# A change to a kernel

A Trainium2 kernel in raw Bass. Each change is traced through the code before it is run; then its result is given, and at the end why.

## The inputs

The reference program's inputs, by name, type and shape:

~~~text
x: float32 [3125, 16]
src: int32 [100000]
dst: int32 [100000]
edge_attr_16: float32 [100000, 16]
edge_attr_8: float32 [100000, 8]
edge_type_8: int32 [100000]
node_vec1: float32 [3125, 1]
L0_gnn_W1: float32 [16, 256]
L0_gnn_b1: float32 [256]
L0_gnn_W2: float32 [256, 256]
L0_gnn_b2: float32 [256]
L0_gnn_root: float32 [16, 16]
L0_gnn_bias: float32 [16]
L0_gnn_gamma: float32 [16]
L0_gnn_beta: float32 [16]
L1_gnn_W_msg_tp: float32 [16, 8, 16]
L1_gnn_W_msg_lin: float32 [16, 16]
L1_gnn_W_upd_tp: float32 [16, 16, 16]
L1_gnn_W_upd_lin: float32 [16, 16]
L2_gnn_W1: float32 [8, 16, 16]
L2_gnn_root1: float32 [16, 16]
L2_gnn_b1: float32 [16]
L2_gnn_W2: float32 [8, 16, 16]
L2_gnn_root2: float32 [16, 16]
L2_gnn_b2: float32 [16]
~~~

## The kernel

This version passes the check below. Parts that the changes do not touch are left out, as marked.

~~~python
import numpy as np
import concourse.bass as bass
from concourse import mybir
from contextlib import ExitStack
ALU = mybir.AluOpType
ACT = mybir.ActivationFunctionType
AX = mybir.AxisListType
F32 = mybir.dt.float32
BF16 = mybir.dt.bfloat16
F16 = mybir.dt.float16
I32 = mybir.dt.int32
I8 = mybir.dt.int8
N_NODES, F, RELATIONS = 3125, 16, 8
EP, T = 125, 8
E = 100000
TILES = E // EP
CHUNKS = TILES // T
PAIRS = CHUNKS // 2
NEAR_OF = {"l0": (0, 0), "l1": (3, 3), "l2a": (4, 4), "l2b": (4, 4), "l3": (4, 4)}
NEARS = 4
NEAR1 = max(NEAR_OF["l1"])
NEAR_PHASES = ("l1", "l2a", "l2b", "l3")
LO = 8
LOCAL = 32
NP = -(-N_NODES // LOCAL)
GROUPS = LOCAL // LO
SLOTS = NP * LOCAL
HI = SLOTS // LO
FULL = N_NODES // LOCAL
REST = N_NODES - FULL * LOCAL
HID = F * F
PART = 3 * F
W = LO * F
ROW1 = F + RELATIONS
BLOCK = 25
NEAR_NP = N_NODES // BLOCK
NEAR_LO = (BLOCK + 1) // 2
KEYS = NEARS + NEAR1
WIDE_LO = 128 // RELATIONS
WIDE_GROUPS = LOCAL // WIDE_LO
WIDE_HI = SLOTS // WIDE_LO
SRC_KEY, SRC_HI, SRC_LO, DST_HI, DST_LO, DST_WIDE_HI, DST_KEY, TYPE, FIELDS = range(9)
EPS = 1e-5
def build(nc, A, out):
    with ExitStack() as ctx:
        def sb(name, shape, dt=F32):
            return ctx.enter_context(nc.sbuf_tensor(name, shape, dt))
        def sem(name):
            return ctx.enter_context(nc.semaphore(name))
        events = {}
        def ev(name):
            if name not in events:
                events[name] = sem(name)
            return events[name]
# ... lines 55 to 61 left out
        near_rows_d = {"l1": nc.dram_tensor("node_rows_l1", [SLOTS, ROW1], F32).ap(),
                       "l2a": nc.dram_tensor("node_rows_l2a", [SLOTS, F], F32).ap(),
                       "l2b": nc.dram_tensor("node_rows_l2b", [SLOTS, F], F32).ap(),
                       "l3": table3}
        SCALAR_TILES = {"l0": 0, "l1": 5, "l2a": 4, "l2b": 4, "l3": 4}
        ident = sb("ident", [128, 128])
        ident16 = sb("ident16", [128, 128], BF16)
        count_hi = sb("count_hi", [EP, HI], F16)
        count_key = sb("count_key", [EP, WIDE_LO * RELATIONS])
        valid = sb("valid", [NP, LOCAL])
        part_of_row = sb("part_of_row", [128, 3])
        ones = sb("ones", [128, NP])
        w1 = sb("w1", [128, HID])
# ... lines 75 to 79 left out
        w2 = sb("w2", [128, 2, HID])
        b1 = sb("b1", [128, 2])
        SQUARE = ("b2", "root", "lin", "upd_lin", "root1", "root2")
        bd = {k: sb(f"bd_{k}", [128, W]) for k in SQUARE}
        on_diagonal = sb("on_diagonal", [128, LO])
        repeated = {k: sb(f"repeated_{k}", [128, F]) for k in ("b2", "root")}
# ... lines 86 to 89 left out
        rows16 = sb("rows16", [NP, 5, F])
# ... lines 91 to 115 left out
        src, dst, typ, work, work2 = (room[:, i * TILES:(i + 1) * TILES].bitcast(I32) for i in range(5))
# ... lines 117 to 138 left out
        near_key_rows = sb("near_key_rows", [CHUNKS, KEYS * EP], F16)
        near_key = sb("near_key", [NEAR_NP, 2, NEARS * EP], F16)
        near_bits = sb("near_bits", [EP, CHUNKS, KEYS], I32)
        near_bits_now = sb("near_bits_now", [EP, 2, NEARS], I32)
        bit_of_byte = sb("bit_of_byte", [EP, 3], I32)
        node_key_int = sb("node_key_int", [NEAR_NP, 2], I32)
# ... lines 145 to 151 stand in the diff
        node_parts1 = reuse(3 * BLOCK * ROW1 // 2).bitcast(BF16).rearrange("p (k w) -> p k w", k=3)
# ... lines 153 to 168 stand in the diff
        rest = sb("rest", [EP, T, F])
        parts = sb("parts", [EP, 2, T, PART], BF16)
        is_lo = sb("is_lo", [EP, 2, T, LO])
        is_type = sb("is_type", [EP, T, RELATIONS])
        mask = sb("mask", [EP, 2, T, LO, F], BF16)
        key_mask = sb("key_mask", [EP, 2, T, WIDE_LO * RELATIONS], BF16)
        distances = sb("distances", [EP, max(T * WIDE_HI, max(SCALAR_TILES.values()) * HI)], BF16)
# ... lines 176 to 181 stand in the diff
        acc = ctx.enter_context(nc.psum_tensor("acc", [128, HI], F32))
        counts = ctx.enter_context(nc.psum_tensor("counts", [128, HI], F32))
        eaT_ps = ctx.enter_context(nc.psum_tensor("eaT_ps", [128, T, EP + 1], BF16))
        rows_ps = ctx.enter_context(nc.psum_tensor("rows_ps", [128, 3, 512], F32))
        bank = [rows_ps[:, i, :] for i in range(3)] + [ctx.enter_context(nc.psum_tensor(f"bank{i}", [128, 512], F32)) for i in (3, 4)]
        turned_ps = eaT_ps[:].rearrange("p t e -> p (t e)").bitcast(F32)
        near_rows_ps = {"l1": rows_ps[0:EP, :, 0:NEAR_LO * ROW1].rearrange("p t (a f) -> p t a f", f=ROW1)}
        for ph in ("l2a", "l2b", "l3"):
            near_rows_ps[ph] = rows_ps[0:EP, 0:2].rearrange("p b (h n) -> p (b h) n", h=2)[:, :, 0:NEAR_LO * F].rearrange(
                "p t (a f) -> p t a f", f=F)
        MESSAGE_BANK = (4, 3)
        PHASES = ("l0", "l1", "l2a", "l2b", "l3")
        S = {}
        for ph in PHASES:
# ... lines 196 to 218 left out
        near_key_in = [sem(f"near_keys_in{s}") for s in range(2)]
# ... lines 220 to 224 left out
        near_picked = sem("near_rows_ready")
        near_outers = sem("near_outer_ready")
# ... lines 227 to 232 stand in the diff
            return CHUNKS * NEAR_PHASES.index(ph)
        def keys_of(ph, s):
            end = KEYS if ph == "l1" else NEARS
            return slice(end - NEAR_OF[ph][s], end)
# ... lines 237 to 264 left out
        def later(chunk, n):
            return not isinstance(chunk, int) or chunk >= n
# ... lines 267 to 280 left out
        def near_chunks(eng, body):
            for chunk in range(2):
                body(chunk, 0, chunk)
            with eng.Fori(1, PAIRS - 2) as pair:
                for s in range(2):
                    body(2 * pair + s, pair, s)
            for chunk in range(CHUNKS - 4, CHUNKS):
# ... lines 288 to 328 stand in the diff
            blocks = {"lin": A["L1_gnn_W_msg_lin"], "upd_lin": A["L1_gnn_W_upd_lin"],
                      "root1": A["L2_gnn_root1"], "root2": A["L2_gnn_root2"]}
            def later_copies(lo):
                rows = slice(lo * F, (lo + 1) * F)
                for k in ("lin", "upd_lin", "root1", "root2"):
                    sp.dma_start(bd[k][rows, rows], blocks[k]).then_inc(ev("diagonals_in"), 16)
                sp.dma_start(bd["msg"][rows, lo, :],
                             A["L1_gnn_W_msg_tp"].rearrange("i j h -> i (j h)")).then_inc(ev("diagonals_in"), 16)
                sp.dma_start(bd["upd"][rows, lo, :].rearrange("h (i k) -> h i k", k=F),
                             A["L1_gnn_W_upd_tp"].rearrange("i h k -> h i k")).then_inc(ev("diagonals_in"), 16)
                for k, w in (("rel1", "L2_gnn_W1"), ("rel2", "L2_gnn_W2")):
                    sp.dma_start(bd[k][rows, lo, :, :], A[w].rearrange("r i o -> i r o")).then_inc(ev("diagonals_in"), 16)
            def load_numbers(ph, chunk, pair, s):
                if later(chunk, 2):
                    sp.wait_ge(S[ph]["rows_in"][s], 16 * far(ph, s) * pair)
                if ph in rows_d:
                    rows = rows_d[ph][:, bass.ds(chunk, 1), :]
# ... lines 346 to 357 stand in the diff
            def pass_near_nodes(ph, rows, into):
                sp.dma_start(near_rows_d[ph].rearrange("(p l) f -> p (l f)", p=NP), rows).then_inc(ev(f"{ph}_nodes_out"), 16)
# ... lines 360 to 362 left out
                load_near_nodes(ph, into)
            def stream_near(ph):
                def body(chunk, pair, s):
# ... lines 366 to 370 left out
                    sp.dma_start(fields[:, s].rearrange("p k t -> p (k t)"),
                                 meta_d[:, bass.ds(chunk, 1), :].rearrange("p c n -> p (c n)")).then_inc(fields_in[s], 16)
                    if ph == "l1":
                        sp.dma_start(ea8[:, s].rearrange("p t f -> p (t f)"),
                                     ea8_d[:, bass.ds(chunk, 1), :].rearrange("p c n -> p (c n)")).then_inc(ea8_in[s], 16)
# ... lines 376 to 378 left out
            def stream_l0():
                ph = "l0"
                def body(chunk, pair, s):
                    if later(chunk, 2):
                        load_numbers(ph, chunk, pair, s)
                        sp.wait_ge(ea_split, 2 * (chunk - 2) + 1)
                        load_ea(chunk, s)
                    if later(chunk, 2):
                        sp.wait_ge(distances_ready, before(ph) + chunk - 1)
                        sp.wait_ge(S[ph]["step"], done(ph, FIELDS_READ[ph], chunk - 2))
                        sp.sem_inc(ev("chunks_begun"), 1)
                    sp.dma_start(fields[:, s].rearrange("p k t -> p (k t)"),
                                 meta_d[:, bass.ds(chunk, 1), :].rearrange("p c n -> p (c n)")).then_inc(fields_in[s], 16)
                for chunk in range(2 + LO):
# ... lines 393 to 400 stand in the diff
                                sp.dma_start(relations[:, i, :],
# ... lines 402 to 408 stand in the diff
                        later_copies(chunk - 2)
                with sp.Fori((2 + LO) // 2, PAIRS) as pair:
# ... lines 411 to 415 left out
            def store_quarters(ph, stage, where):
                n = stage.shape[1] // GROUPS
# ... lines 418 to 425 stand in the diff
            store_fields(slice(0, 4))
            sp.wait_ge(ev("fields_stored"), 16)
# ... lines 428 to 448 left out
            sp.wait_ge(ev("stored"), 16 * len(as_nodes))
        @block.gpsimd
        def _(pool):
# ... lines 452 to 455 left out
            pool.iota(node_key_int[:], pattern=[[1, 2]], base=0, channel_multiplier=2).then_inc(ev("node_keys_set"), 1)
# ... lines 457 to 472 left out
        def _(pe):
            def add_chunk(ph, chunk, s, tiles=range(T), first=False, last=False):
                for t in tiles:
                    for k in range(3):
                        mm = pe.matmul(acc[:, :], stationary[:, s, k, t, :, :].rearrange("p a b -> p (a b)"),
                                       one_hot[:, s, t, :], start=first and t == 0 and k == 0,
                                       stop=last and t == T - 1 and k == 2)
                    if ph == "l0":
                        mm = pe.matmul(counts[:, 0:WIDE_HI], key_mask[:, s, t, :], wide_one_hot[:, s, t, :],
                                       start=first and t == 0, stop=last and t == T - 1)
                    if ph == "l1":
                        mm = pe.matmul(counts[:, :], mask[:, s, t, :, :].rearrange("p a b -> p (a b)"), one_hot[:, s, t, :],
                                       start=first and t == 0, stop=last and t == T - 1)
                if T - 1 in tiles:
                    mm.then_inc(added, 1)
            def turn_h(name):
                pe.wait_ge(h_ready, turn(name))
                for c in range(GROUPS):
                    mm = pe.transpose(bank[0][:, c * NP:(c + 1) * NP], h[:, c * LO:(c + 1) * LO, :].rearrange("p l f -> p (l f)"),
                                      ident[0:NP, 0:NP])
                mm.then_inc(h_turned, 1)
                pe.wait_ge(hT_ready, turn(name))
            def times(name, into, w):
                for c in range(GROUPS):
                    mm = pe.matmul(into[0:NP, c * W:(c + 1) * W], hT[:, c, :], bd[w][:, :], start=True, stop=True)
                mm.then_inc(ev(name), 1)
# ... lines 499 to 505 left out
            def turn_back(ph, source=None, ready=None):
                pe.wait_ge(ev(ready or f"{ph}_aggT"), 1)
                for c in range(GROUPS):
                    mm = pe.transpose(bank[1][0:NP, c * W:(c + 1) * W], (source or aggT)[:, :, c], ident[:, :])
                mm.then_inc(ev(f"{ph}_agg"), 1)
            pe.wait_ge(ev("ident_in"), 16)
            turn_h("l0")
# ... lines 513 to 524 stand in the diff
            pe.matmul(counts[:, 0:WIDE_HI], zero_stationary, zero_moving[:, 0:WIDE_HI], start=True, stop=False)
            def turn_ea(chunk, s):
                pe.wait_ge(ea_copied, 3 * (chunk + 1))
                if later(chunk, 1):
                    pe.wait_ge(eaT_ready, chunk)
                for t in range(T):
                    mm = pe.transpose(eaT_ps[:, t, 0:EP],
                                      stack[:, s, t, :, :].rearrange("p a b -> p (a b)"), ident16[0:EP, 0:EP])
                mm.then_inc(ea_turned, 1)
# ... lines 534 to 541 left out
            def edge_weights(chunk):
                pe.wait_ge(h1_ready, 4 * chunk + 4)
                for q in range(T // 2):
                    if q >= 2 or later(chunk, 1):
                        pe.wait_ge(w_used, 4 * chunk + q - 1)
                    for j in range(2):
                        t = 2 * q + j
                        for half in range(2):
                            mm = pe.matmul(bank[2 + q % 2][0:EP, j * HID:(j + 1) * HID],
                                           h1T[:, half, t * EP:(t + 1) * EP], w2[:, half, :],
                                           start=half == 0, stop=half == 1)
                    mm.then_inc(w_made, 1)
            def l0(chunk, pair, s, last):
# ... lines 555 to 568 left out
                hidden(chunk, 2)
                hidden(chunk, 3)
                part_of_sums(5, T)
# ... lines 572 to 577 stand in the diff
                    for n in (CHUNKS - 2, CHUNKS - 1):
                        pe.wait_ge(operands, before("l0") + n + 1)
                        pe.wait_ge(scalar_hot, before("l0") + n + 1)
                        add_chunk("l0", n, n % 2, last=n == CHUNKS - 1)
# ... lines 582 to 584 left out
            for k in ("mean", "var"):
                pe.wait_ge(ev(f"bn_{k}_in"), 1)
                pe.matmul(bank[0][0:NP, 0:F], ones[0:NP, :], chan[:, :], start=True, stop=True).then_inc(ev(f"bn_{k}_sum"), 1)
            pe.wait_ge(ev("cntT_ready"), 1)
            for c in range(WIDE_GROUPS):
# ... lines 590 to 596 stand in the diff
                if ph == "l3" and later(chunk, 1):
                    pe.wait_ge(ev("l3_near_placed"), chunk)
                parts_of, f = (node_parts1[0:NEAR_NP], ROW1) if ph == "l1" else (node_parts[:], F)
                for t in range(NEAR_OF[ph][s]):
                    for g, (first, end) in enumerate(((0, NEAR_LO), (NEAR_LO, BLOCK))):
                        for k in range(3):
                            mm = pe.matmul(near_rows_ps[ph][:, t, 0:end - first, :].rearrange("p a f -> p (a f)"),
                                           near_one_hot[:, g, t * EP:(t + 1) * EP],
                                           parts_of[:, k, first * f:end * f], start=g == 0 and k == 0, stop=g == 1 and k == 2)
                mm.then_inc(near_gathered, 1)
            def near_turn(ph, chunk, s):
                pe.wait_ge(near_outers, chunks_before(ph) + chunk + 1)
                for t in range(NEAR_OF[ph][s]):
                    mm = pe.transpose(turned_ps[:, t * EP:(t + 1) * EP],
                                      near_outer[:, t, :, :].rearrange("p r f -> p (r f)"), ident[0:EP, 0:EP])
                mm.then_inc(near_turned, 1)
            def near_messages(ph, chunk, s):
                pe.wait_ge(near_copied, chunks_before(ph) + chunk + 1)
                weights = message_weights[:, :] if ph == "l1" else relations[:, "ab".index(ph[2]), :]
                for t in range(NEAR_OF[ph][s]):
                    mm = pe.matmul(bank[MESSAGE_BANK[s]][0:EP, t * F:(t + 1) * F], near_outerT[:, t * EP:(t + 1) * EP],
                                   weights, start=True, stop=True)
                mm.then_inc(near_done, 1)
# ... lines 620 to 651 left out
            for c in range(GROUPS):
                mm = pe.transpose(bank[4][0:NP, c * W:(c + 1) * W], degT[:, :, c], ident[:, :])
# ... lines 654 to 676 left out
        def _(act):
# ... lines 678 to 688 left out
                tiles = list(enumerate(range(T - (T if ph == "l0" else SCALAR_TILES[ph]), T)))
# ... lines 690 to 699 left out
            def hi_one_hots(ph, chunk, s, reused):
# ... lines 701 to 703 left out
                into = wide_one_hot[:, s] if ph == "l0" else one_hot[:, s, T - SCALAR_TILES[ph]:T, :]
                into = into.rearrange("p t n -> p (t n)")
                act.activation(into, distances[:, 0:into.shape[1]], ACT.Relu, scale=-1.0, bias=ones[0:EP, 0:1]).then_inc(scalar_hot, 1)
            def turned(name):
                act.wait_ge(h_turned, turn(name))
                act.copy(hT[:].rearrange("p a b -> p (a b)"), bank[0][:, 0:HI]).then_inc(hT_ready, 1)
# ... lines 710 to 724 left out
            act.wait_ge(ev("edges_in"), 48)
            act.copy(fields_all[:, :, TYPE, :].bitcast(F32), typ[:].rearrange("p (c t) -> p c t", t=T)
                     ).then_inc(ev("fields_converted"), 1)
# ... lines 728 to 736 stand in the diff
            def spread(chunk, pair, s, k):
                if k == 0:
                    act.wait_ge(ea_in[s], 16 * (pair + 1))
                    if later(chunk, 2):
# ... lines 741 to 745 left out
                act.copy(stack[:, s, :, 3 * k:3 * k + n, :],
                         source[:, :, None, :].to_broadcast([EP, T, n, F])).then_inc(ea_copied, 1)
            for k in range(3):
                spread(0, 0, 0, k)
            def l0(chunk, pair, s, last):
                act.wait_ge(ea_turned, chunk + 1)
                act.copy(eaT[:].rearrange("p (t e) -> p t e", t=T), eaT_ps[:, :, 0:EP]).then_inc(eaT_ready, 1)
                for g in range(4):
                    act.wait_ge(h1_made, 4 * chunk + g + 1)
                    half, side = g % 2, g // 2
                    act.activation(h1T[:, half, side * 4 * EP:(side + 1) * 4 * EP], bank[g % 2][:, 0:4 * EP], ACT.Relu,
# ... lines 757 to 762 stand in the diff
                hi_distances("l0", chunk, pair, s)
                if not last:
                    spread(chunk + 1, pair + s, 1 - s, 1)
# ... lines 766 to 771 stand in the diff
            standard("ln1")
            turned("l1")
            relation_rows("l1", stage1)
            standard("in_degree")
            def silus(chunk, s):
                scale = float(1.0 / np.float32(np.sqrt(F * RELATIONS)))
                act.wait_ge(near_done, chunks_before("l1") + chunk + 1)
# ... lines 779 to 783 left out
            def near_copy(ph, chunk, s):
                act.wait_ge(near_turned, chunks_before(ph) + chunk + 1)
                if later(chunk, 1):
                    act.wait_ge(near_done, chunks_before(ph) + chunk)
                act.copy(near_outerT[:, 0:NEAR_OF[ph][s] * EP], turned_ps[:, 0:NEAR_OF[ph][s] * EP]).then_inc(near_copied, 1)
            def near_bits_of(ph, chunk, s):
                if later(chunk, 2) or ph != "l1":
                    act.wait_ge(near_picked, chunks_before(ph) + chunk - 1)
                bits = near_bits[:, bass.ds(chunk, 1), keys_of(ph, s)].rearrange("p c k -> p (c k)")
                act.copy(near_bits_now[:, s, 0:NEAR_OF[ph][s]].bitcast(I8), bits.bitcast(I8)).then_inc(near_bits_in, 1)
            def near_place(chunk, s):
                act.wait_ge(near_picked, chunks_before("l3") + chunk + 1)
                act.copy(gathered2[:, s, far("l3", s):T, :], near_rows_ps["l3"][:, 0:NEAR_OF["l3"][s], 0, :]).then_inc(ev("l3_near_placed"), 1)
# ... lines 797 to 849 left out
        def _(dve):
            chained = sem("vector_chain")
            count = [0]
            def link(ins, event=None, value=1):
                if event:
                    signal = ev(event) if isinstance(event, str) else event
                    ins.then_inc(signal, 1)
                    dve.wait_ge(signal, value)
                    return
                count[0] += 1
                ins.then_inc(chained, 1)
                dve.wait_ge(chained, count[0])
# ... lines 862 to 878 left out
            def inverse_root(name, into):
                link(dve.tensor_scalar(stat[:], stat[:], 1.0, None, ALU.max), f"{name}_var")
                dve.wait_ge(ev(f"{name}_std"), 1)
                link(dve.reciprocal(into[:], stat2[:]))
            def flat(t):
                return t[:].rearrange("p l f -> p (l f)")
# ... lines 885 to 912 stand in the diff
                                  repeated[k][:, None, :].to_broadcast([128, LO, F]), ALU.mult).then_inc(ev("l0_diagonals"), 1)
            dve.wait_ge(ev("edges_in"), 48)
            def by_chunk(v):
                return v[:].rearrange("p (c t) -> p c t", t=T)
            for v, k, shift, low in ((src, SRC_HI, 3, 0), (src, SRC_LO, 0, LO - 1), (dst, DST_HI, 3, 0), (dst, DST_LO, 0, LO - 1)):
                dve.tensor_scalar(fields_all[:, :, k, :], by_chunk(v), low or shift, None,
                                  ALU.bitwise_and if low else ALU.logical_shift_right).then_inc(ev("field_made"), 1)
            dve.tensor_copy(stage0[:, :, 0:F], h[:])
            dve.wait_ge(ev("l0_b2_made"), 1)
            dve.tensor_copy(stage0[:, :, F:2 * F], bank[1][0:NP, :].rearrange("p (l f) -> p l f", f=F)).then_inc(ev("l0_stage_ready"), 1)
            dve.tensor_scalar(fields_all[:, :, DST_WIDE_HI, :], by_chunk(dst), 4, None,
                              ALU.logical_shift_right).then_inc(ev("field_made"), 1)
            link(dve.tensor_scalar(work2[:], dst[:], WIDE_LO - 1, None, ALU.bitwise_and))
            link(dve.tensor_scalar(work[:], work2[:], 3, None, ALU.logical_shift_left))
            dve.tensor_tensor(fields_all[:, :, DST_KEY, :], by_chunk(work), by_chunk(typ), ALU.bitwise_or).then_inc(ev("field_made"), 1)
# ... lines 928 to 930 left out
            dve.wait_ge(ev("ident_in"), 16)
            dve.tensor_copy(ident16[:], ident[:]).then_inc(ev("ident16_made"), 1)
            def split_ea(chunk, s, k):
                source, into = ((ea[:, s], ea_rest), (ea_rest[:], ea_rest2))[k]
                dve.wait_ge(ea_copied, 3 * chunk + k + 1)
                dve.tensor_tensor(into[:], source, stack[:, s, :, 3 * k, :], ALU.subtract).then_inc(ea_split, 1)
            split_ea(0, 0, 0)
            dve.wait_ge(ev("w1_in"), 64)
            dve.wait_ge(ev("consts_in"), 64)
# ... lines 940 to 943 left out
            link(dve.tensor_tensor(w1_lo[:], w1_rest[:], w1_mid[:], ALU.subtract))
            link(dve.tensor_scalar(w1_rest[:], w1_hi[:], part_of_row[:, 0:1], None, ALU.mult))
            link(dve.scalar_tensor_tensor(w1[:], w1_mid[:], part_of_row[:, 1:2], w1_rest[:], ALU.mult, ALU.add))
            dve.scalar_tensor_tensor(w1_stack[:], w1_lo[:], part_of_row[:, 2:3], w1[:], ALU.mult, ALU.add).then_inc(ev("w1_stacked"), 1)
            dve.wait_ge(ev("rows16_in"), 80)
# ... lines 949 to 954 stand in the diff
                return fields[:, s, k, t:t + 1].bitcast(F32)
            def matches(into, counted, s, k, n):
                return dve.tensor_tensor(into, counted[:, None, 0:n].to_broadcast([EP, T, n]),
                                         fields[:, s, k, :].bitcast(F32)[:, :, None].to_broadcast([EP, T, n]), ALU.is_equal)
            count_lo = count_key[:, 0:LO]
# ... lines 960 to 993 left out
            def l0(chunk, pair, s, last):
                st = Steps("l0", chunk, s)
# ... lines 996 to 998 left out
                def multiply(q):
# ... lines 1000 to 1002 left out
                    dve.tensor_tensor(product[:, q % 2], bank[2 + q % 2][0:EP, :].rearrange("p (t i o) -> p t i o", t=2, i=F),
                                      gathered0[:, s, 2 * q:2 * q + 2, 0:F][:, :, :, None].to_broadcast([EP, 2, F, F]),
                                      ALU.mult).then_inc(w_used, 1)
# ... lines 1006 to 1019 left out
                st.mark(dve.tensor_tensor(msg[:, s], raw[:, s], gathered0[:, s, :, F:2 * F], ALU.add))
                one_hots("l0", s, (1,))
# ... lines 1022 to 1027 stand in the diff
                part = [into[:, k, :] for k in range(3)]
                link(dve.tensor_copy(part[0], source))
                link(dve.tensor_tensor(left, source, part[0], ALU.subtract))
                link(dve.tensor_copy(part[1], left))
                link(dve.tensor_tensor(part[2], left, part[1], ALU.subtract), event)
            def near_types(ph, chunk, s):
                n = NEAR_OF[ph][s]
                number = near_type[:, bass.ds(chunk, 1), :].rearrange("p c j -> p (c j)")
                number = number[:, number.shape[1] - n:]
                dve.tensor_tensor(near_is_type[:, 0:n], count_key[:, None, 0:LO].to_broadcast([EP, n, LO]),
                                  number[:, :, None].to_broadcast([EP, n, LO]), ALU.is_equal)
            def near_begin(ph, chunk, pair, s, groups=(0, 1)):
# ... lines 1040 to 1046 stand in the diff
            HALVINGS = 3
            def near_finish(ph, chunk, pair, s, following=True):
                def fill(g):
                    if following:
                        near_begin(ph, chunk + 1, pair + s, 1 - s, (g,))
                count, before_this = NEAR_OF[ph][s], chunks_before(ph) + chunk
# ... lines 1053 to 1079 left out
                    return
                dve.wait_ge(near_picked, before_this + 1)
                if later(chunk, 1) or ph != "l1":
# ... lines 1083 to 1089 stand in the diff
                                  factor[:, :, :, None].to_broadcast([EP, count, RELATIONS, F]),
                                  ALU.mult).then_inc(near_outers, 1)
            def begin_chunk(ph, chunk, pair, s):
                dve.wait_ge(fields_in[s], fields_in_by(ph, pair))
                Steps(ph, chunk, s).mark(matches(is_lo[:, s], count_lo, s, SRC_LO if ph == "l1" else DST_LO, LO))
# ... lines 1095 to 1105 left out
            dve.wait_ge(added, before("l0") + CHUNKS)
# ... lines 1107 to 1138 left out
            dve.tensor_copy(stage1[:, :, RELATIONS * F:], node_rows1[0:NP, :, F:ROW1]).then_inc(ev("inverse_counts"), 1)
# ... lines 1140 to 1144 left out
                st = Steps("l1", chunk, s)
# ... lines 1146 to 1263 left out
def constants():
    part = np.arange(128)[:, None] // F % 3 == np.arange(3)[None, :]
    return {
        "c_valid": (np.arange(SLOTS) < N_NODES).reshape(NP, LOCAL).astype(np.float32),
        "c_ident": np.eye(128, dtype=np.float32),
        "c_hi": np.tile(np.arange(HI, dtype=np.float16), (EP, 1)),
        "c_key": np.tile(np.arange(WIDE_LO * RELATIONS, dtype=np.float32), (EP, 1)),
# ... lines 1271 to 1287 left out
~~~

## The check

Each version is built for the chip and then run in the instruction-level simulator with its race detector on. The run must end, and the outputs must be finite and agree with the reference within bounds. A version can fail by a data race, a semaphore race, a deadlock, NaN or inf, wrong values, a read of memory that it has not written, or a refusal by the build. The simulator fills memory that was never written with NaN and refuses most reads of bytes that still belong to an earlier tile.

## Change 1, to the kernel above

~~~diff
--- before.py
+++ after.py
@@ -145,7 +145,7 @@
         node_key = sb("node_key", [NEAR_NP, 2])
         near_type = sb("near_type", [EP, CHUNKS, NEARS])
         near_inverse = sb("near_inverse_counts", [EP, 2, NEAR1, RELATIONS])
-        near_ea8 = sb("near_ea8", [EP, CHUNKS, NEAR1 * RELATIONS])
+        near_ea8 = sb("near_ea8", [EP, 2, NEAR1, RELATIONS])
         message_weights = sb("message_weights", [RELATIONS * F, F])
         node_rows1 = reuse(LOCAL, ROW1)
         near_nodes1 = reuse(BLOCK * ROW1)
@@ -153,16 +153,12 @@
         h1_room = h1T[:].rearrange("p a b -> p (a b)")
         near_one_hot = h1_room[0:NEAR_NP, 0:NEARS * EP].bitcast(BF16).rearrange("p (c n) -> p c n", c=2)
         near_outerT = h1_room[:, NEARS * EP:2 * NEARS * EP]
-        near_work = [h1_room[0:EP, i * CHUNKS * KEYS:(i + 1) * CHUNKS * KEYS].bitcast(I32).rearrange(
-            "p (c k) -> p c k", c=CHUNKS) for i in range(2)]
         near_is_type = sb("near_is_type", [EP, NEARS, RELATIONS])
         near_outer = reused[:, TILES * FIELDS - NEARS * W:].rearrange("p (t r f) -> p t r f", t=NEARS, r=RELATIONS)
         relations = sb("relation_weights", [RELATIONS * F, 2, F])
         node_hi = sb("node_hi", [NP, GROUPS])
         node_left = sb("node_left", [NEAR_NP, BLOCK * ROW1])
         product = sb("product", [EP, 2, 2, F, F])
-        near_work.append(product[:].rearrange("p a b c d -> p (a b c d)")[:, 0:CHUNKS * KEYS].bitcast(I32).rearrange(
-            "p (c k) -> p c k", c=CHUNKS))
         product1 = reuse(T, RELATIONS * F)
         msg = sb("msg", [EP, 2, T, F])
         raw = sb("raw", [EP, 2, T, F])
@@ -176,6 +172,10 @@
         wide_one_hot = sb("wide_one_hot", [EP, 2, T, WIDE_HI], BF16)
         one_hot = sb("one_hot", [EP, 2, T, HI], BF16)
         stationary = sb("stationary", [EP, 2, 3, T, LO, F], BF16)
+        near_work = [stationary[:, 1].rearrange("p k t a f -> p (k t a f)").bitcast(F32)[:, i * CHUNKS * KEYS:(i + 1) * CHUNKS * KEYS].bitcast(I32).rearrange(
+            "p (c k) -> p c k", c=CHUNKS) for i in range(2)]
+        near_work.append(product[:].rearrange("p a b c d -> p (a b c d)")[:, 0:CHUNKS * KEYS].bitcast(I32).rearrange(
+            "p (c k) -> p c k", c=CHUNKS))
         zeros = sb("zeros", [EP, HI + W], BF16)
         zero_moving, zero_stationary = zeros[:, 0:HI], zeros[:, HI:]
         spare = sb("spare", [EP, 5])
@@ -227,6 +227,8 @@
         near_turned = sem("near_outer_transposed")
         near_copied = sem("near_outerT_ready")
         near_done = sem("near_messages_ready")
+        def near_keys_in_by(ph, pair):
+            return 32 * (pair + 1) if ph == "l1" else 16 * (PAIRS + chunks_before(ph) // 2 + pair + 1)
         def far(ph, s):
             return T - NEAR_OF[ph][s]
         def chunks_before(ph):
@@ -288,41 +290,31 @@
                 body(chunk, chunk // 2, chunk % 2)
         def follows(chunk, n):
             return not isinstance(chunk, int) or chunk + n < CHUNKS
-        as_nodes = [(slice(0, FULL), slice(0, LOCAL), slice(0, FULL * LOCAL)),
+        EVEN = FULL // 16 * 16
+        as_nodes = [(slice(0, EVEN), slice(0, LOCAL), slice(0, EVEN * LOCAL)),
+                    (slice(EVEN, FULL), slice(0, LOCAL), slice(EVEN * LOCAL, FULL * LOCAL)),
                     (slice(FULL, NP), slice(0, REST), slice(FULL * LOCAL, N_NODES))]
         WIDE_BANKS = (2, 3, 0)
+        FIELD_PIECES, FIELDS_STORED_AT = (4, 12, 40, 70, CHUNKS), (1, 2, 4, 6)
         block = ctx.enter_context(nc.Block())
         @block.sync
         def _(sp):
             sp.wait_ge(ev("x_cleared"), 1)
             for p, l, n in as_nodes:
                 sp.dma_start(x[p, l, :], A["x"][n].rearrange("(p l) f -> p l f", l=l.stop)).then_inc(ev("x_in"), 16)
+            sp.dma_start(ident[:], A["c_ident"]).then_inc(ev("ident_in"), 16)
+            for k, w in (("b2", A["L0_gnn_b2"].rearrange("(i o) -> i o", o=F)), ("root", A["L0_gnn_root"])):
+                sp.dma_start(repeated[k][:], w[None].to_broadcast([LO, F, F])).then_inc(ev("l0_blocks_in"), 16)
+            sp.dma_start(on_diagonal[:], A["c_diagonal"]).then_inc(ev("l0_blocks_in"), 16)
             sp.dma_start(src[:], A["src"].rearrange("(p t) -> p t", p=EP)).then_inc(ev("edges_in"), 16)
             sp.dma_start(dst[:], A["dst"].rearrange("(p t) -> p t", p=EP)).then_inc(ev("edges_in"), 16)
             sp.dma_start(typ[:], A["edge_type_8"].rearrange("(p t) -> p t", p=EP)).then_inc(ev("edges_in"), 16)
-            for k, w in (("b2", A["L0_gnn_b2"].rearrange("(i o) -> i o", o=F)), ("root", A["L0_gnn_root"])):
-                sp.dma_start(repeated[k][:], w[None].to_broadcast([LO, F, F])).then_inc(ev("l0_blocks_in"), 16)
-            sp.dma_start(on_diagonal[:], A["c_diagonal"]).then_inc(ev("l0_blocks_in"), 16)
-            sp.dma_start(ident[:], A["c_ident"]).then_inc(ev("ident_in"), 16)
-            sp.dma_start(w1[:], A["L0_gnn_W1"][None].to_broadcast([128 // F, F, HID])).then_inc(ev("w1_in"), 16)
-            sp.dma_start(part_of_row[:], A["c_part"]).then_inc(ev("w1_in"), 16)
-            for a in range(2):
-                sp.dma_start(b1[:, a:a + 1], A["L0_gnn_b1"][a * 128:(a + 1) * 128][:, None]).then_inc(ev("w1_in"), 16)
             ea_d = A["edge_attr_16"].rearrange("(p c t) f -> p c (t f)", p=EP, t=T)
             ea8_d = A["edge_attr_8"].rearrange("(p c t) f -> p c (t f)", p=EP, t=T)
             rows_d = {ph: A[k].rearrange("(p c t) -> p c t", p=EP, t=T) for ph, k in (("l0", "src"), ("l1", "dst"), ("l3", "src"))}
             def load_ea(chunk, s):
                 sp.dma_start(ea[:, s].rearrange("p t f -> p (t f)"),
                              ea_d[:, bass.ds(chunk, 1), :].rearrange("p c n -> p (c n)")).then_inc(ea_in[s], 16)
-            for s in range(2):
-                load_ea(s, s)
-            sp.dma_start(w2[:], A["L0_gnn_W2"].rearrange("(a p) n -> p a n", a=2)).then_inc(ev("w2_in"), 16)
-            sp.dma_start(count_hi[:], A["c_hi"]).then_inc(ev("consts_in"), 16)
-            sp.dma_start(count_key[:], A["c_key"]).then_inc(ev("consts_in"), 16)
-            sp.dma_start(valid[:], A["c_valid"]).then_inc(ev("consts_in"), 16)
-            sp.dma_start(node_hi[:], A["c_node_hi"]).then_inc(ev("consts_in"), 16)
-            for i, k in enumerate(("L0_gnn_bias", "L0_gnn_gamma", "L0_gnn_beta", "L2_gnn_b1", "L2_gnn_b2")):
-                sp.dma_start(rows16[:, i, :], A[k][None, :].to_broadcast([NP, F])).then_inc(ev("rows16_in"), 16)
             def store_fields(chunks):
                 sp.dma_start(meta_d[:, chunks].rearrange("p c (k t) -> p c k t", k=FIELDS),
                              fields_all[:, chunks]).then_inc(ev("fields_stored"), 16)
@@ -346,12 +338,32 @@
                 else:
                     rows = meta_d[:, bass.ds(chunk, 1), SRC_KEY * T:(SRC_KEY + 1) * T]
                 sp.dma_start(row_numbers[:, s, :], rows.rearrange("p c n -> p (c n)")).then_inc(numbers_in[s], 16)
+            sp.dma_start(w1[:], A["L0_gnn_W1"][None].to_broadcast([128 // F, F, HID])).then_inc(ev("w1_in"), 16)
+            sp.dma_start(part_of_row[:], A["c_part"]).then_inc(ev("w1_in"), 16)
+            for a in range(2):
+                sp.dma_start(b1[:, a:a + 1], A["L0_gnn_b1"][a * 128:(a + 1) * 128][:, None]).then_inc(ev("w1_in"), 16)
+            for s in range(2):
+                load_ea(s, s)
+                load_numbers("l0", s, 0, s)
+            sp.dma_start(w2[:], A["L0_gnn_W2"].rearrange("(a p) n -> p a n", a=2)).then_inc(ev("w2_in"), 16)
+            sp.dma_start(count_hi[:], A["c_hi"]).then_inc(ev("consts_in"), 16)
+            sp.dma_start(count_key[:], A["c_key"]).then_inc(ev("consts_in"), 16)
+            sp.dma_start(valid[:], A["c_valid"]).then_inc(ev("consts_in"), 16)
+            sp.dma_start(node_hi[:], A["c_node_hi"]).then_inc(ev("consts_in"), 16)
+            for i, k in enumerate(("L0_gnn_bias", "L0_gnn_gamma", "L0_gnn_beta", "L2_gnn_b1", "L2_gnn_b2")):
+                sp.dma_start(rows16[:, i, :], A[k][None, :].to_broadcast([NP, F])).then_inc(ev("rows16_in"), 16)
             def load_near_keys(ph, chunk, s):
                 if later(chunk, 2) or ph != "l1":
                     sp.wait_ge(near_hot, chunks_before(ph) + chunk - 1)
                 n, at = NEAR_OF[ph][s] * EP, keys_of(ph, s).start * EP
                 sp.dma_start(near_key[:, s, 0:n], near_key_d[bass.ds(chunk, 1), at:at + n].to_broadcast([NEAR_NP, n])
                              ).then_inc(near_key_in[s], 16)
+                if ph == "l1":
+                    if later(chunk, 2):
+                        sp.wait_ge(near_outers, chunk - 1)
+                    sp.dma_start(near_ea8[:, s].rearrange("p t r -> p (t r)"),
+                                 ea8_d[:, bass.ds(chunk, 1), (T - NEAR1) * RELATIONS:].rearrange("p c n -> p (c n)")
+                                 ).then_inc(near_key_in[s], 16)
             def load_near_nodes(ph, into):
                 sp.dma_start(into, near_rows_d[ph][0:N_NODES, :].rearrange("(p l) f -> p (l f)", p=NEAR_NP)
                              ).then_inc(ev(f"{ph}_nodes_in"), 16)
@@ -393,8 +405,11 @@
                     if chunk == 4:
                         sp.wait_ge(ev("fields_stored"), 32)
                     body(chunk, chunk // 2, chunk % 2)
-                    if chunk == 1:
-                        store_fields(slice(4, CHUNKS))
+                    if chunk in FIELDS_STORED_AT:
+                        n = FIELDS_STORED_AT.index(chunk)
+                        store_fields(slice(FIELD_PIECES[n], FIELD_PIECES[n + 1]))
+                    if chunk == 1 + LO:
+                        sp.wait_ge(ev("fields_stored"), 16 * len(FIELD_PIECES))
                     if chunk >= 2:
                         if chunk == 2:
                             for i in range(2):
@@ -402,7 +417,6 @@
                                              A[f"L2_gnn_W{i + 1}"].rearrange("r i o -> (r i) o")).then_inc(ev("diagonals_in"), 16)
                             sp.dma_start(message_weights[:],
                                          A["L1_gnn_W_msg_tp"].rearrange("i j h -> j i h")).then_inc(ev("diagonals_in"), 16)
-                            sp.dma_start(near_ea8[:], ea8_d[:, :, (T - NEAR1) * RELATIONS:]).then_inc(ev("diagonals_in"), 16)
                             sp.wait_ge(ev("near_keys_turned"), 1)
                             sp.dma_start(near_key_d, near_key_rows[:]).then_inc(ev("near_keys_stored"), 16)
                             sp.wait_ge(ev("diagonals_cleared"), len(bd) - 2)
@@ -418,8 +432,6 @@
                 for c in range(GROUPS):
                     sp.wait_ge(ev(f"{ph}_wide_read"), 2 * (c + 1))
                     sp.dma_start(where[:, c * n:(c + 1) * n], stage[:, c * n:(c + 1) * n]).then_inc(table_in, 16)
-            for s in range(2):
-                load_numbers("l0", s, 0, s)
             store_table("l0", stage0[:].rearrange("p l f -> p (l f)"), table0.rearrange("(p l) f -> p (l f)", p=NP))
             sp.wait_ge(ev("fields_converted"), FIELDS - 1)
             sp.wait_ge(ev("row_keys_made"), 1)
@@ -513,12 +525,6 @@
             pe.wait_ge(ev("l0_diagonals"), 2)
             times("l0_b2_made", bank[1], "b2")
             times("l0_root_made", bank[2], "root")
-            pe.wait_ge(ev("near_keys_made"), 1)
-            keys = near_work[0].bitcast(F32)
-            for j in range(KEYS):
-                into, at = (bank[4], j) if j < NEARS else (bank[3], j - NEARS)
-                mm = pe.transpose(into[0:CHUNKS, at * EP:(at + 1) * EP], keys[:, :, j], ident[0:EP, 0:EP])
-            mm.then_inc(ev("near_keys_in_psum"), 1)
             pe.wait_ge(ev("ident16_made"), 1)
             pe.wait_ge(ev("zeros_set"), 1)
             pe.matmul(acc[:, :], zero_stationary, zero_moving, start=True, stop=False)
@@ -572,6 +578,12 @@
                 if not later(chunk, 1):
                     pe.wait_ge(ev("w2_in"), 16)
                     pe.wait_ge(ev("l0_rooted"), 1)
+                    pe.wait_ge(ev("near_keys_made"), 1)
+                    keys = near_work[0].bitcast(F32)
+                    for j in range(KEYS):
+                        into, at = (bank[4], j) if j < NEARS else (bank[3], j - NEARS)
+                        mm = pe.transpose(into[0:CHUNKS, at * EP:(at + 1) * EP], keys[:, :, j], ident[0:EP, 0:EP])
+                    mm.then_inc(ev("near_keys_in_psum"), 1)
                     pe.wait_ge(ev("near_keys_turned"), 1)
                 edge_weights(chunk)
                 if last:
@@ -590,7 +602,7 @@
                 mm = pe.transpose(bank[4][0:NP, c * 128:(c + 1) * 128], cntT[:, :, c], ident[:, :])
             mm.then_inc(ev("cnt_turned"), 1)
             turn_h("l1")
-            pe.wait_ge(ev("diagonals_in"), 16 * (8 * LO + 4))
+            pe.wait_ge(ev("diagonals_in"), 16 * (8 * LO + 3))
             wide("l1", "msg")
             def near_rows(ph, chunk, s):
                 pe.wait_ge(near_hot, chunks_before(ph) + chunk + 1)
@@ -728,9 +740,6 @@
             for n, k in enumerate((SRC_HI, SRC_LO, DST_HI, DST_LO, DST_WIDE_HI, DST_KEY)):
                 act.wait_ge(ev("field_made"), n + 1)
                 act.copy(fields_all[:, :, k, :].bitcast(F32), fields_all[:, :, k, :]).then_inc(ev("fields_converted"), 1)
-            act.wait_ge(ev("near_keys_in_psum"), 1)
-            act.copy(near_key_rows[:, 0:NEARS * EP], bank[4][0:CHUNKS, 0:NEARS * EP])
-            act.copy(near_key_rows[:, NEARS * EP:], bank[3][0:CHUNKS, 0:NEAR1 * EP]).then_inc(ev("near_keys_turned"), 1)
             act.wait_ge(ev("w1_in"), 64)
             act.wait_ge(ev("ones_set"), 1)
             act.wait_ge(ev("consts_in"), 64)
@@ -757,6 +766,8 @@
                                    bias=b1[:, half:half + 1]).then_inc(h1_ready, 1)
                 if later(chunk, 1):
                     hi_one_hots("l0", chunk - 1, 1 - s, later(chunk, 3))
+                else:
+                    turn_near_keys()
                 if not last:
                     spread(chunk + 1, pair + s, 1 - s, 0)
                 masks("l0", chunk, s)
@@ -766,6 +777,10 @@
                     spread(chunk + 1, pair + s, 1 - s, 2)
                 else:
                     hi_one_hots("l0", chunk, s, True)
+            def turn_near_keys():
+                act.wait_ge(ev("near_keys_in_psum"), 1)
+                act.copy(near_key_rows[:, 0:NEARS * EP], bank[4][0:CHUNKS, 0:NEARS * EP])
+                act.copy(near_key_rows[:, NEARS * EP:], bank[3][0:CHUNKS, 0:NEAR1 * EP]).then_inc(ev("near_keys_turned"), 1)
             pairs_of_ends(act, l0)
             act.wait_ge(ev("bn_var"), 1)
             act.activation(chan[:], chan2[:], ACT.Sqrt).then_inc(ev("bn_std"), 1)
@@ -885,28 +900,8 @@
             dve.memset(zeros[:], 0.0).then_inc(ev("zeros_set"), 1)
             dve.memset(spare[:], 1.0).then_inc(ev("spare_set"), 1)
             link(dve.memset(bit_of_byte[:], 1))
-            dve.wait_ge(ev("x_in"), 32)
+            dve.wait_ge(ev("x_in"), 16 * len(as_nodes))
             layernorm("ln0", turned_as="l0")
-            dve.wait_ge(ev("edges_in"), 48)
-            for n in range(2):
-                link(dve.scalar_tensor_tensor(bit_of_byte[:, n + 1:n + 2], bit_of_byte[:, n:n + 1], 8 << n, bit_of_byte[:, n:n + 1],
-                                              ALU.logical_shift_left, ALU.bitwise_or))
-            near_of = [(slice(0, NEARS), src[:].rearrange("p (c t) -> p c t", t=T)[:, :, T - NEARS:]),
-                       (slice(NEARS, KEYS), dst[:].rearrange("p (c t) -> p c t", t=T)[:, :, T - NEAR1:])]
-            for at, number in near_of:
-                link(dve.tensor_scalar(near_work[0][:, :, at], number, 5243, None, ALU.mult))
-            link(dve.tensor_scalar(near_work[1], near_work[0], 16, None, ALU.logical_shift_right))
-            link(dve.tensor_scalar(near_work[2], near_work[1], 1, None, ALU.logical_shift_right))
-            link(dve.scalar_tensor_tensor(near_work[2], near_work[1], NEAR_LO, near_work[2], ALU.mult, ALU.subtract))
-            link(dve.tensor_copy(near_work[0].bitcast(F32), near_work[1]), "near_keys_made")
-            for at, number in near_of:
-                link(dve.tensor_tensor(near_work[1][:, :, at], number, near_work[2][:, :, at], ALU.subtract))
-            link(dve.scalar_tensor_tensor(near_work[2], near_work[1], 7, near_work[1], ALU.logical_shift_left, ALU.bitwise_or))
-            link(dve.scalar_tensor_tensor(near_work[1], near_work[2], 14, near_work[2], ALU.logical_shift_left, ALU.bitwise_or))
-            dve.tensor_tensor(near_bits[:], near_work[1], bit_of_byte[:, 2:3, None].to_broadcast([EP, CHUNKS, KEYS]),
-                              ALU.bitwise_and).then_inc(ev("near_bits_made"), 1)
-            dve.wait_ge(ev("node_keys_set"), 1)
-            link(dve.tensor_copy(node_key[:], node_key_int[:]))
             for k in ("b2", "root"):
                 dve.wait_ge(ev("l0_blocks_in"), 48)
                 dve.tensor_tensor(bd[k][:].rearrange("p (a b) -> p a b", a=LO), on_diagonal[:, :, None].to_broadcast([128, LO, F]),
@@ -949,6 +944,25 @@
             link(dve.tensor_tensor(t1[:], row(BIAS), over(valid), ALU.mult))
             dve.wait_ge(ev("l0_root_made"), 1)
             dve.tensor_tensor(flat(rooted), bank[2][0:NP, :], flat(t1), ALU.add).then_inc(ev("l0_rooted"), 1)
+            for n in range(2):
+                link(dve.scalar_tensor_tensor(bit_of_byte[:, n + 1:n + 2], bit_of_byte[:, n:n + 1], 8 << n, bit_of_byte[:, n:n + 1],
+                                              ALU.logical_shift_left, ALU.bitwise_or))
+            near_of = [(slice(0, NEARS), src[:].rearrange("p (c t) -> p c t", t=T)[:, :, T - NEARS:]),
+                       (slice(NEARS, KEYS), dst[:].rearrange("p (c t) -> p c t", t=T)[:, :, T - NEAR1:])]
+            for at, number in near_of:
+                link(dve.tensor_scalar(near_work[0][:, :, at], number, 5243, None, ALU.mult))
+            link(dve.tensor_scalar(near_work[1], near_work[0], 16, None, ALU.logical_shift_right))
+            link(dve.tensor_scalar(near_work[2], near_work[1], 1, None, ALU.logical_shift_right))
+            link(dve.scalar_tensor_tensor(near_work[2], near_work[1], NEAR_LO, near_work[2], ALU.mult, ALU.subtract))
+            link(dve.tensor_copy(near_work[0].bitcast(F32), near_work[1]), "near_keys_made")
+            for at, number in near_of:
+                link(dve.tensor_tensor(near_work[1][:, :, at], number, near_work[2][:, :, at], ALU.subtract))
+            link(dve.scalar_tensor_tensor(near_work[2], near_work[1], 7, near_work[1], ALU.logical_shift_left, ALU.bitwise_or))
+            link(dve.scalar_tensor_tensor(near_work[1], near_work[2], 14, near_work[2], ALU.logical_shift_left, ALU.bitwise_or))
+            dve.tensor_tensor(near_bits[:], near_work[1], bit_of_byte[:, 2:3, None].to_broadcast([EP, CHUNKS, KEYS]),
+                              ALU.bitwise_and).then_inc(ev("near_bits_made"), 1)
+            dve.wait_ge(ev("node_keys_set"), 1)
+            link(dve.tensor_copy(node_key[:], node_key_int[:]))
             dve.wait_ge(ev("fields_converted"), FIELDS - 1)
             dve.tensor_copy(near_type[:], fields_all[:, :, TYPE, T - NEARS:T].bitcast(F32))
             def scalar_field(s, k, t):
@@ -1022,6 +1036,8 @@
                 st.wait("msg")
                 split(st, msg[:, s], lambda k: one_hots("l0", s, ((2, 3), (4, 5), (6,), (7,))[k]))
                 st.mark(matches(key_mask[:, s], count_key, s, DST_KEY, WIDE_LO * RELATIONS))
+                if s == 1 and not later(chunk, 2):
+                    dve.wait_ge(ev("near_keys_in_psum"), 1)
                 to_stationary("l0", chunk, s, parts, lambda: st.wait("low"))
             pairs_of_ends(dve, l0)
             def split_nodes(source, into, left, event):
@@ -1040,7 +1056,7 @@
                 n = NEAR_OF[ph][s] * EP
                 for g in groups:
                     if g == 0:
-                        dve.wait_ge(near_key_in[s], 16 * (chunks_before(ph) // 2 + pair + 1))
+                        dve.wait_ge(near_key_in[s], near_keys_in_by(ph, pair))
                     ins = dve.tensor_scalar(near_one_hot[:, g, 0:n], near_key[:, s, 0:n], node_key[:, g:g + 1], None, ALU.is_equal)
                     if g == 1:
                         ins.then_inc(near_hot, 1)
@@ -1083,7 +1099,7 @@
                     dve.wait_ge(near_turned, before_this)
                 if ph == "l1":
                     dve.tensor_copy(near_inverse[:, s, 0:count], rows[:, :, 0, F:ROW1])
-                    factor = near_ea8[:, bass.ds(chunk, 1), :].rearrange("p c (t r) -> p (c t) r", t=NEAR1)[:, NEAR1 - count:]
+                    factor = near_ea8[:, s, NEAR1 - count:]
                 else:
                     factor = near_is_type[:, 0:count]
                 dve.tensor_tensor(near_outer[:, 0:count], rows[:, :, 0:1, 0:F].to_broadcast([EP, count, RELATIONS, F]),
~~~

### Trace

1. Hunks in the diff's order.
 - `near_ea8` shrinks from all chunks to `[EP, 2, NEAR1, RELATIONS]`.
 - `near_work` moves from `h1_room` to `stationary[:, 1]`; the third piece stays on `product`.
 - `near_keys_in_by` is new, the count awaited on `near_key_in`.
 - `as_nodes` becomes three pieces; `FIELD_PIECES` and `FIELDS_STORED_AT` are new.
 - SP start order: `ident`, the l0 blocks, w1, ea and `load_numbers` are rearranged.
 - `load_near_keys` gains a second DMA for l1, on `near_key_in[s]`.
 - `stream_l0`: the single `store_fields(slice(4, CHUNKS))` becomes four stores, with a new wait at chunk 9; the whole `near_ea8` load is dropped.
 - PE: the near-key transposes (banks 4 and 3) move into l0 chunk 0; `diagonals_in` is awaited at `8 * LO + 3`.
 - ACT: the key copies move into `turn_near_keys` in chunk 0.
 - DVE: the `x_in` wait changes, the near-key arithmetic moves after `l0_rooted`, a `near_keys_in_psum` wait is added, and the `near_begin` wait and `factor` change.

2. `near_ea8`. Source: `ea8_d` has 8*8 = 64 elements per chunk, and `(T - NEAR1) * RELATIONS` = 40, so 24 elements go into a 3*8 slot. The l1 count is 3, so `near_ea8[:, s, NEAR1 - count:]` is `[EP, 3, 8]`. Overwrite: chunk 2 waits `near_outers >= 1`, the outer of chunk 0; chunk 50 waits 49, the outer of chunk 48. The last reader of the slot has therefore completed. The shape and the reuse close.

3. Counts on `near_key_in`. Can a later DMA fill the wait? In l1 each slot gets 32 per pair. DVE waits 32 for pair 0, 32*26 at pair 25 and 1600 at pair 49. The key load for chunk+2 waits on `near_hot` of this chunk, which DVE raises only after its own wait, and the ea8 load follows it on SP. So each wait is on the full number issued. For l2a, pair 0: 16*(50 + 50 + 0 + 1) = 1616 = 1600 + 16. For l2b it is 16*(50+100+1) = 2416 = 1600 + 800 + 16. The arithmetic closes.

4. `near_work` size. CHUNKS*KEYS = 700 words, two pieces 5600 B; `stationary[:, 1]` holds 3*8*8*16*2 = 6144 B. It fits. Writers of that slot: `to_stationary` for chunk 1 on DVE. PE reads piece 0 in the transposes, and `if s == 1 and not later(chunk, 2): dve.wait_ge(ev("near_keys_in_psum"), 1)` stands before that overwrite. Piece 1 is read by DVE only, for `near_bits`; the later `link(dve.tensor_copy(node_key...))` waits on that queue, which is strict FIFO according to the Trainium skill's PSUM page. This closes for the printed lines.

5. Banks and the cycle in chunk 0. PE: the hidden matmuls use banks 0 and 1, then PE waits `l0_rooted`, `near_keys_made`, writes banks 4 and 3, and waits `near_keys_turned` before `edge_weights` touches bank 3. ACT does the four h1 activations, then `turn_near_keys()`, which waits only on PE's transposes. DVE raises `near_keys_made` before its first l0 chunk, and `l0_rooted` before that. PE no longer waits for the keys before `ident16_made`. No wait points backwards. `turn_near_keys` is defined before `pairs_of_ends(act, l0)` calls the body. SP waits `near_keys_turned` at chunk 2, after chunk 0 has raised it.

6. Does `src` survive to the moved arithmetic? It is a view of `room`, whose other views are in lines left out. No printed line overwrites `src` or `dst` before it. The question stays with unseen lines.

7. `as_nodes`: EVEN = 97 // 16 * 16 = 96. The pieces are 0:96, 96:97 and 97:98, with nodes 0:3072, 3072:3104 and 3104:3125. These cover everything. `x_in` is awaited at 48, all three. `stored` uses `len(as_nodes)`.
 `diagonals_in`: 2 relation weights + 1 message weight + 8*LO = 8*LO + 3. This matches.
 `load_numbers("l0", s, 0, s)` comes after its definition and `rows_d`; `later(0 or 1, 2)` is false, so it waits for nothing.

8. The field stores. Issue order on SP:
 - `store_fields(slice(0, 4))`, then `sp.wait_ge(ev("fields_stored"), 16)`: one issued, one awaited.
 - chunk 1: `FIELDS_STORED_AT.index(1)` = 0, store 4:12. Issued total 32.
 - chunk 2: index 1, store 12:40. Issued total 48.
 - chunk 3: none.
 - chunk 4, before its body: `sp.wait_ge(ev("fields_stored"), 32)`, then the load of `meta_d` chunk 4.
 - chunk 4 after the body: store 40:70; chunk 6: store 70:100; chunk 9: wait 80, which is the full total of five.
 The waits at 16 and 80 are on everything issued. The wait at 32 is not: 48 have been issued. Before the change only 0:4 and 4:CHUNKS existed, so 32 was then the full total.

9. Can something else order store 4:12 before the wait of 32? Before the wait of 32 SP waits in the bodies of chunks 2 and 3 on `rows_in`, `ea_split`, `distances_ready` and `step`, and in the chunk 2 block on `near_keys_turned` and `diagonals_cleared`. Each comes from work on chunks 0 and 1, whose fields lie in store 0:4; none is raised by completion of store 4:12. Both stores run from one issuing engine, but the Trainium skill's DMA page states that completion is not FIFO per issuing engine, and that two DMAs in flight on one semaphore let a wait pass through the later DMA's early increments. Here, with 16 from the first store, the other 16 may be a mixture of increments from 4:12 and 12:40. So the threshold 32 can be met while part of `meta_d` chunks 4 to 11 has not landed.

10. Remaining reads. Chunks 5 to 9 rely on the same wait of 32, since the wait of 80 comes after the chunk 9 body. Chunks 10 and later come after 80 and are sound. The risk is confined to the middle threshold.

11. Ranking. The `fields_stored` wait at 32 is ambiguous in the issue structure itself, on every schedule, and comes in l0 at chunk 4. The `room` question of step 6 rests on unseen lines. The forecast is that the race detector objects to the wait at 32 as one that different increments can meet.

Verdict before the run: it fails with a semaphore race (chance of passing: 12 in 100).

### Result

The version failed with a semaphore race.

~~~text
SemaphoreRace: SP (I-130) waits for semaphore $166 fields_stored >= 32, which can be met by SP (I-89) (incremented it to 32) and also by SP (I-98) (incremented it to 48): on hardware the wait may pass after either.
~~~

## Trying a fix

Steps 8 and 9 found this fault: `fields_stored >= 32` is the wait at chunk 4, I-89 and I-98 are the stores 4:12 and 12:40. This repair awaits all 48 issued; raising the threshold keeps every piece and its place. The printed wait at 80 needs no change.

~~~diff
--- before.py
+++ after.py
@@ -404,5 +404,5 @@
                 for chunk in range(2 + LO):
                     if chunk == 4:
-                        sp.wait_ge(ev("fields_stored"), 32)
+                        sp.wait_ge(ev("fields_stored"), 48)
                     body(chunk, chunk // 2, chunk % 2)
                     if chunk in FIELDS_STORED_AT:
~~~

At chunk 4 exactly three stores are issued, so 48 needs every increment of each; store 40:70 is issued by SP after this wait and cannot disturb it. Chunks 4 to 9 then read landed fields, and 80 covers the rest. The wait needs only DMA completions, so no cycle arises. What remains is a second fault in the moved key arithmetic, or a left-out wait on an old total; both look less likely than a pass. Chance of passing: 80 in 100.

The patched version passed the check.

The run confirms that 48, the total issued at chunk 4, removes the race; the patched version was not run on a chip. This cures the fault, with all five pieces kept. It gives up an overlap: the load of chunk 4 now also waits for store 12:40, whose rows no chunk before 12 reads. A wait of 32 just before store 12:40 is issued would be another place to mend.

## Why change 1 failed

The deciding rule is in the Trainium skill's DMA page: each engine adds its own increment, so two DMAs in flight on one semaphore can fill a lower count together. Before the change only `store_fields(slice(4, CHUNKS))` followed 0:4, so the awaited count was the full total. A stale read of `meta_d` was not run.

The trace in hindsight. The forecast was right, and by the reported cause. Step 8 decided it by counting the stores, and step 9 added the DMA page's rule.

One part of step 9 is false: after listing `near_keys_turned` and `diagonals_cleared` it says "Each comes from work on chunks 0 and 1". `near_keys_turned` follows key arithmetic over all `CHUNKS` of `src` and `dst`, and `diagonals_cleared` by its name follows the clearing of the `bd` blocks. The conclusion stands, since neither is raised by a store's completion.

Step 6 left open a question about `room` that rests on left-out lines. The patched version keeps that code and passed, so the check found no fault there. The step places all other views of `room` in left-out lines, but the printed line that makes `src` also makes `dst`, `typ`, `work` and `work2` as views of it, each on its own columns. The sums in steps 2, 3, 4 and 7 recount correctly.

To carry over. When one DMA store is split into several on the same semaphore, compare each wait's threshold with the total issued at that point. A threshold below the total is ambiguous if a store that it does not count was issued without being ordered after the increments that it does count. Raise it to the total, or place the wait before the next store is issued, where its threshold equals the total.
